# Zero-fill of the part of the first record buffer that the aliased input copy leaves free, in the sparse path's GpSimd setup

A Trainium2 kernel in raw Bass, reviewed for correctness before it was run.

## The reference

~~~python
import numpy as np
import jax
import jax.numpy as jnp
def _softmax(x, axis=-1):
    return jax.nn.softmax(x, axis=axis)
def _gelu(x):
    return jax.nn.gelu(x, approximate=True)
def _silu(x):
    return jax.nn.silu(x)
def _sigmoid(x):
    return jax.nn.sigmoid(x)
def _layernorm(x, axis=-1, eps=1e-05):
    m = jnp.mean(x, axis=axis, keepdims=True)
    v = jnp.var(x, axis=axis, keepdims=True)
    return (x - m) / jnp.sqrt(v + eps)
def _scatter_add(tgt, idx, src, axis=0):
    return tgt.at[idx].add(src)
def _segment_sum(src, seg, n):
    return jax.ops.segment_sum(src, seg, n)
kernel_name = 'mk_adj_preln_d2_adj_r2_2c888b'
def setup_inputs(seed: int=0):
    np.random.seed(seed)
    _w = jnp.asarray
    def _rec_inputs():
        import jax
        import jax.numpy as jnp
        _gk = jax.random.key(seed)
        x = -0.001003 + 1 * jax.random.normal(jax.random.fold_in(_gk, 1), (6144, 128), jnp.float32)
        _a = jax.random.bernoulli(jax.random.fold_in(_gk, 2), 0.000325521, (6144, 6144))
        adj = _a.astype(jnp.int32)
        return (x, adj)
    x, adj = _rec_inputs()
    def _L0_gnn_setup():
        import jax, jax.numpy as jnp
        import numpy as np
        M = 6144
        N = 6144
        D = 128
        TEMPERATURE = 0.07
        NEG_PAD = jnp.float32(-2 ** 32 + 1)
        key = jax.random.key(seed)
        k1, k2, k3, k4 = jax.random.split(key, 4)
        xx_anchor = jax.random.normal(k1, (M, D), dtype=jnp.float32)
        inp = jax.random.normal(k2, (N, D), dtype=jnp.float32)
        adj = (jax.random.uniform(k3, (M, N)) < 0.002).astype(jnp.int32)
        limit = jnp.sqrt(6.0 / (D + D)).astype(jnp.float32)
        weight = jax.random.uniform(k4, (D, D), minval=-limit, maxval=limit, dtype=jnp.float32)
        return {'xx_anchor': xx_anchor, 'input': inp, 'adj': adj, 'weight': weight}
    _L0_gnn_all = _L0_gnn_setup()
    _L0_gnn_in = {k: v for k, v in _L0_gnn_all.items() if k in ('input', 'weight')}
    del _L0_gnn_all
    def _L1_gnn_setup():
        import jax, jax.numpy as jnp
        import numpy as np
        N = 4096
        IN = 128
        OUT = 128
        THR = 0.0001
        ALPHA = 0.2
        NEG = -1000000000.0
        key = jax.random.key(seed)
        k1, k2, k3, k4 = jax.random.split(key, 4)
        inp = jax.random.normal(k1, (N, IN), jnp.float32)
        W = jax.random.normal(k2, (IN, OUT), jnp.float32) * (1.414 * np.sqrt(2.0 / (IN + OUT)))
        a = jax.random.normal(k3, (2 * OUT, 1), jnp.float32) * (1.414 * np.sqrt(2.0 / (2 * OUT + 1)))
        adj = jax.random.randint(k4, (N, N), 0, 2, jnp.int32)
        return {'input': inp, 'W': W, 'a': a, 'adj': adj, 'M': N}
    _L1_gnn_all = _L1_gnn_setup()
    _L1_gnn_in = {k: v for k, v in _L1_gnn_all.items() if k in ('W', 'a')}
    del _L1_gnn_all
    return {'x': x, 'adj': adj, 'L0_gnn_input': _L0_gnn_in['input'], 'L0_gnn_weight': _L0_gnn_in['weight'], 'L1_gnn_W': _L1_gnn_in['W'], 'L1_gnn_a': _L1_gnn_in['a']}
def reference(x, adj, L0_gnn_input, L0_gnn_weight, L1_gnn_W, L1_gnn_a):
    import jax
    import jax.numpy as jnp
    def _L0_gnn_ref(xx_anchor, input, adj, weight):
        import jax, jax.numpy as jnp
        import numpy as np
        M = 6144
        N = 6144
        D = 128
        TEMPERATURE = 0.07
        NEG_PAD = jnp.float32(-2 ** 32 + 1)
        anchor_adj = jnp.einsum('md,de,ne->mn', xx_anchor, weight, input)
        scores = jnp.where(adj > 0, anchor_adj, NEG_PAD)
        atten = jax.nn.softmax(scores / TEMPERATURE, axis=1)
        return atten @ input
    def _L1_gnn_ref(input, W, a, adj, M):
        import jax, jax.numpy as jnp
        import numpy as np
        N = 4096
        IN = 128
        OUT = 128
        THR = 0.0001
        ALPHA = 0.2
        NEG = -1000000000.0
        h = input @ W
        a_src = a[:OUT, 0]
        a_dst = a[OUT:, 0]
        e = jax.nn.leaky_relu((h[:M] @ a_src)[:, None] + (h @ a_dst)[None, :], negative_slope=ALPHA)
        valid = (adj[:M] > 0) & (h.sum(axis=1) != 0)[None, :]
        att = jax.nn.softmax(jnp.where(valid, e, NEG), axis=1)
        att = jnp.where(valid, att, 0.0)
        L = valid.sum(axis=1).astype(h.dtype)
        top = att.max(axis=1)
        attention = jnp.where(att >= THR, att, 0.0) * L[:, None]
        attention = jnp.where((top > THR)[:, None], attention, 0.0)
        h_prime = attention @ h
        return jax.nn.elu(h[:M] + h_prime)
    h = jnp.maximum(_layernorm(x, axis=-1), 0.0)
    x = x + _L0_gnn_ref(h, L0_gnn_input, adj, L0_gnn_weight)
    h = jnp.maximum(_layernorm(x, axis=-1), 0.0)
    x = x + _L1_gnn_ref(h, L1_gnn_W, L1_gnn_a, adj, 6144)
    return x
_drawn_inputs = setup_inputs
def setup_inputs(seed=0):
    import zlib
    import numpy as np
    out = dict(_drawn_inputs(seed))
    spreads = {}
    factors = {}
    for name, (base, spread) in spreads.items():
        noise = np.random.default_rng([zlib.crc32(name.encode()), seed]).standard_normal(out[name].shape)
        drawn = base * np.exp(spread * noise) if base else spread * noise
        out[name] = jnp.asarray(drawn.astype(out[name].dtype))
    for name, factor in factors.items():
        out[name] = (out[name] * factor).astype(out[name].dtype)
    return out
~~~

## The kernel before

This version failed with a data race:

~~~text
RaceCondition: Single-core race (core 0)
WRITE(E0) without proper synchronization with prior op WRITE(E0) which is Pool instruction #33, but this WRITE is only synchronized with Pool instructions through #25. The current op is SDMA packets on HWDGE queue of SP (qSPDynamicHW) engines 0,1,2,3,4,5,6,7,8,9,10,11,12,13,14,15 (#14 on engine 0).
Prior Instruction I-475 :  PL Memset out=[dt.float32@E0_set+6026:[[6288, 128], [1, 262]]] mode=Const constant=0 
Current Instruction I-70 :  SP DMACopy out=[dt.float32@E0_set:[[6288, 128], [1, 6144]]] in=[dt.float32@in_L0_gnn_input_set:[[6144, 128], [1, 6144]]] queue=qSPDynamicHW mode=Copy oob_is_err=True cce_op=AluOpType.bypass single_packet=False ant_dge_precooked=True  update:S[inp_loaded]+=16
~~~

Parts that the change does not touch are left out, as marked.

~~~python
import concourse.bass as bass
from concourse import mybir
import itertools
from contextlib import ExitStack
F32 = mybir.dt.float32
BF16 = mybir.dt.bfloat16
I32 = mybir.dt.int32
U32 = mybir.dt.uint32
U8 = mybir.dt.uint8
F8 = mybir.dt.float8e4
ALU = mybir.AluOpType
ACT = mybir.ActivationFunctionType
AX = mybir.AxisListType.X
P = 128
EPS = 1e-5
TEMPERATURE = 0.07
NEG_PAD = float(-2 ** 32 + 1)
NEG = -1000000000.0
THR = 0.0001
ALPHA = 0.2
RSQRT_SEED = float(0x5F3759DF)
LIMIT = 0
# ... lines 23 to 44 left out
def dense_path(nc, x, adj, inp, w0, w1, a, out):
    N, D = x.shape
    T = N // P
    C = 512
    NC = N // C
    Q = C // P
# ... lines 51 to 54 left out
    with ExitStack() as ctx:
        def sb(name, shape, dt=F32):
            return ctx.enter_context(nc.sbuf_tensor("d_" + name, shape, dt))
        def sem(name):
            return ctx.enter_context(nc.semaphore("d_" + name))
# ... lines 60 to 94 left out
        def pb(name):
            return ctx.enter_context(nc.psum_tensor("d_" + name, [P, C], F32))
# ... lines 97 to 358 left out
def fast_path(nc, x, adj, inp, w0, w1, a, out, overflow):
    N, D = x.shape
    T = N // P
    B = 4
    SIZES = [B] * (T // B)
    PART = 16
    NB = len(SIZES)
    FROM = [sum(SIZES[:b]) for b in range(NB)]
    FOLD = 512
    BLOCKS = N // FOLD
    G = 3
    THIRD = N // G
    TB = THIRD // FOLD
    RING = 4
    QUARTERS = 4
    NKEY = QUARTERS * 8
    LEVELS = 3
    SLOTS = 16
    BG = B * G
    LW = 2 * SLOTS + 1
    LP = LW + 1
    FEW = 4
    REC = D + 3
    BIAS_E = 127
    FAR = 1e30
    KEY_BITS = 9
    SMALL = 448
    PIECES = 3
    RW = PIECES * SLOTS
    GAP = 512.0
    Q = 8
    NQ = T // Q
    QG = Q * G
    PK = 3 * PIECES + 1
    inp_v = inp.rearrange("(p t) d -> p t d", p=P)
    a_v = a.rearrange("(k d) o -> d (k o)", k=2)
    tables = [nc.dram_tensor(f"table{g}", [THIRD, REC], F32, kind="Internal").ap() for g in range(G)]
# ... lines 396 to 404 left out
    with ctx:
        def sb(name, shape, dt=F32):
            return ctx.enter_context(nc.sbuf_tensor(name, shape, dt))
        def sem(name):
            return ctx.enter_context(nc.semaphore(name))
        def bank(name):
            return ctx.enter_context(nc.psum_tensor(name, [P, 512], F32))
        x_all = sb("x_all", [P, T, D])
        E0 = sb("E0", [P, T, REC])
        arena = sb("arena", [P, 2 * T * REC])
        inp_sb = E0[:].rearrange("p t c -> p (t c)")[:, 0:T * D].rearrange("p (t d) -> p t d", d=D)
        ring = arena[:, 0:RING * THIRD].bitcast(I32).rearrange("p (r c) -> p r c", r=RING)
        sign = arena[:, RING * THIRD:RING * THIRD * 3 // 2].bitcast(BF16).rearrange("p (r c) -> p r c", r=RING)
        E = [E0[:]] + [arena[:, i * T * REC:(i + 1) * T * REC].rearrange("p (t c) -> p t c", c=REC) for i in range(2)]
        X_late = arena[:, T * REC:T * REC + BG * D].rearrange("p (e d) -> p e d", d=D)
        R_all = sb("R_all", [P, T * G, P], F8)
        RT_all = sb("RT_all", [P, T * G, P], F8)
# ... lines 422 to 450 left out
        X = sb("X", [P, 2, BG, D])
# ... lines 452 to 463 left out
        sc = sb("sc", [P, B, SLOTS])
        ex = sb("ex", [P, B, SLOTS])
        mi = sb("mi", [P, B, 2])
        mi_w = sb("mi_w", [P, B, 2])
        mi3 = sb("mi3", [P, B, PIECES, 2], BF16)
        mie = sb("mie", [P, BG, 2])
        d_e = sb("d_e", [P, BG])
        x_e = sb("x_e", [P, BG])
        p_e = sb("p_e", [P, BG])
        stats = sb("stats", [P, PART, 6])
        mv = sb("mv", [P, B, 2])
        var = sb("var", [P, B])
        rstd = sb("rstd", [P, B])
        shift = sb("shift", [P, B])
        half_var = sb("half_var", [P, B])
        newton = sb("newton", [P, B])
        mv_x = sb("mv_x", [P, PART, 2])
        var_x = sb("var_x", [P, PART])
        half_x = sb("half_x", [P, PART])
        newton_x = sb("newton_x", [P, PART])
        rstd_x = sb("rstd_x", [P, T])
        shift_x = sb("shift_x", [P, T])
        hs = sb("hs", [P, 2, B, REC])
        hs_b = hs[:].rearrange("p q b c -> p (q b c)").bitcast(BF16).rearrange("p (q b c) -> p q b c", q=2, b=B)
        cap = sb("cap", [P, B])
        dst_w = sb("dst_w", [P, B])
        ident = sb("ident", [P, P])
        step_of = sb("step_of", [P, P], BF16)
        ones = sb("ones", [P, P])
        inp_sum = sb("inp_sum", [P, D])
        tri_lt = sb("tri_lt", [P, P], BF16)
        tri_le = sb("tri_le", [P, P], BF16)
        bits = sb("bits", [P, BLOCKS, P], BF16)
        key_one = sb("key_one", [P, P], BF16)
        key_add = sb("key_add", [P, FOLD], BF16)
        iota_b = sb("iota_b", [P, P], BF16)
        slot_of = sb("slot_of", [P, BG, SLOTS], BF16)
        half_c = sb("half_c", [P, 1])
        zero_c = sb("zero_c", [P, 1])
        mean_b = sb("mean_b", [P, D])
        w_sb = sb("w_sb", [P, 2, D])
        w1_t = sb("w1_t", [P, P])
        w1_s = sb("w1_s", [P, 3])
        a_sb = sb("a_sb", [P, 3])
        K = [bank("K0"), bank("K1")]
        SA, SB = bank("SA"), bank("SB")
        G0, G1 = bank("G0"), bank("G1")
        W0, W1 = bank("W0"), bank("W1")
        def spread_bank(t):
            return [G0, G1, W0, G0][t]
        def one_hot_bank(k):
            return [G1, G0][k % 2]
        adj_loaded = [sem(f"adj_loaded{i}") for i in range(RING)]
        x_loaded, w_loaded, inp_loaded = sem("x_loaded"), sem("w_loaded"), sem("inp_loaded")
        key_const, pool_const, pool_chain, chain = sem("key_const"), sem("pool_const"), sem("pool_chain"), sem("chain")
        below_r, R_made, RT_made, lists3_r = sem("below_r"), sem("R_made"), sem("RT_made"), sem("lists3_r")
        act_chain = sem("act_chain")
        wt_r, wt_kept, ws_r, mean_r, init_r = sem("wt_r"), sem("wt_kept"), sem("ws_r"), sem("mean_r"), sem("init_r")
        ws_kept, mean_kept, inp_summed, empty_r, mean_added, RT_r = (sem(s) for s in (
            "ws_kept", "mean_kept", "inp_summed", "empty_r", "mean_added", "RT_r"))
        signed, folded, keys_used = sem("signed"), sem("folded"), sem("keys_used")
        deg_r, pref_r, R_r, lists_r, lists_kept = sem("deg_r"), sem("pref_r"), sem("R_r"), sem("lists_r"), sem("lists_kept")
        idx_r = sem("idx_r")
        X_r = [sem(f"X_r{b}") for b in range(NB)]
        spread_r, spread_used = sem("spread_r"), sem("spread_used")
        so_r, rows_r, centred, ex_r, p_r, pe_r, d_r, exp_e_r, RTp_r = (sem(s) for s in (
            "so_r", "rows_r", "centred", "ex_r", "p_r", "pe_r", "d_r", "exp_e_r", "RTp_r"))
        att_r, ln_r, ln_x_r = sem("att_r"), sem("ln_r"), sem("ln_x_r")
        hid_r, hid_turned, hid_kept, h_r, h_kept, rec_r = (sem(s) for s in (
            "hid_r", "hid_turned", "hid_kept", "h_r", "h_kept", "rec_r"))
        table_stored = [sem("table_stored0"), sem("table_stored1")]
        hx_r, hx_turned, hx_kept, g_made, g_high, g3_r = (sem(s) for s in (
            "hx_r", "hx_turned", "hx_kept", "g_made", "g_high", "g3_r"))
        over_r, over_sum = sem("over_r"), sem("over_sum")
        E_r = [[sem(f"E{g}_r{i}") for i in range(NQ)] for g in range(G)]
        h2_r = [sem("h2_r0"), sem("h2_r1")]
        take_r, rows2_r, cen2, ex2_r, pk_r, shares2_r, d2_r, exp2_e_r, RTp2_r, att2_r, z_r, e_r, out_r, out_stored = (
            sem(s) for s in ("take_r", "rows2_r", "cen2", "ex2_r", "pk_r", "shares2_r", "d2_r", "exp2_e_r", "RTp2_r",
                             "att2_r", "z_r", "e_r", "out_r", "out_stored"))
        def tiles(b):
            return bass.ds(FROM[b], SIZES[b])
        def edges(b):
            return bass.ds(FROM[b] * G, SIZES[b] * G)
        def wait(eng, s, value):
            if value > 0:
                eng.wait_ge(s, value)
        def x_of(b):
            return X_late if b == NB - 1 else X[:, b % 2]
        def att_of(b):
            return {NB - 2: K[1], NB - 1: K[0]}.get(b, W1)
        def small_of(b):
            return SA[:, SMALL:SMALL + 3 * SIZES[b]]
        def cols(bank_, b):
            return bank_[:, 0:SIZES[b] * D].rearrange("p (b m) -> p b m", m=D)
        def quads(bank_):
            return bank_[:].rearrange("p (b m) -> p b m", b=B)
        X_flat = X[:].rearrange("p q e d -> p (q e d)")
        def late(start):
            return X_flat[:, start:start + B * D].rearrange("p (b d) -> p b d", d=D)
        RTp2 = [RTp[:], X_flat[:, 0:BG * P].rearrange("p (e r) -> p e r", r=P)]
        z = [late(BG * P), late(BG * P + B * D)]
        zr = [late(BG * P + 2 * B * D), hid[:]]
        h2 = [hs[:, q, :, 0:D] for q in range(2)]
        sel = [b[:, 0:QG * RW].rearrange("p (t g c s) -> p t g c s", t=Q, g=G, c=PIECES) for b in (
            g3[:].rearrange("p c b d -> p (c b d)"), below[:].rearrange("p e r -> p (e r)"))]
        cand_w = cand[:].rearrange("p b l e -> p (b l e)")
        above_w = above[:].rearrange("p g b s -> p (g b s)")
        sm = code_f[:, 112:112 + B]
        sc2, vm2, ex2 = (cand_w[:, i * Q * SLOTS:(i + 1) * Q * SLOTS].rearrange("p (t s) -> p t s", s=SLOTS)
                         for i in range(3))
        pk, pk_w = (above_w[:, i * Q * 3:(i + 1) * Q * 3].rearrange("p (t k) -> p t k", k=3) for i in range(2))
        pk3 = above_w[:, 48:48 + Q * PK // 2].bitcast(BF16).rearrange("p (t k) -> p t k", k=PK)
        u_e = above_w[:, 96:96 + QG].rearrange("p (t g) -> p t g", g=G)
        x2_e, w_e = above_w[:, 120:120 + QG], above_w[:, 144:144 + QG]
        m3 = code_f[:, 0:3 * QG].rearrange("p (e k) -> p e k", k=3)
        nval, sm2 = code_f[:, 80:80 + Q], code_f[:, 96:96 + Q]
        RPARTS = [sum((SIZES[k] * G + 3) // 4 for k in range(b)) for b in range(NB + 1)]
        def parts_of(b):
            return RPARTS[b + 1] - RPARTS[b]
        S2 = [W0, W1]
        S3 = [SA, SB]
        att2 = [K[0], K[1], G0, G1]
        def halves(j):
            return [b for b in range(NB) if FROM[b] // B == j]
        def rows4(j):
            return bass.ds(j * B, B)
        def rows8(i):
            return bass.ds(i * Q, Q)
        def edges8(i):
            return bass.ds(i * QG, QG)
        with nc.Block() as block:
            @block.sync
            def _(sp):
                def store(b):
                    sp.wait_ge(rec_r, b + 1)
                    sp.dma_start(table_of(b), hs[:, b % 2, 0:SIZES[b], :]).then_inc(table_stored[b % 2], 16)
                for n in range(NB):
                    for u in range(SIZES[n]):
                        for third in range(G):
                            load = (FROM[n] + u) * G + third
                            wait(sp, signed, load - RING + 1)
                            sp.dma_start(ring[:, load % RING, :],
                                         rows_of(adj, n)[:, u, third * THIRD:(third + 1) * THIRD]
                                         ).then_inc(adj_loaded[load % RING], 16)
                            if load == RING - 1:
                                sp.dma_start(w_sb[:, 0, :], w0).then_inc(w_loaded, 16)
                                sp.dma_start(w_sb[:, 1, :], w1).then_inc(w_loaded, 16)
                                sp.dma_start(a_sb[:, 0:2], a_v, allow_slow_non_contiguous=True).then_inc(w_loaded, 16)
                                full = (NB - 2) * B
                                sp.dma_start(x_all[:, 0:full, :].rearrange("p (b j) d -> p b j d", j=B),
                                             x[0:full * P, :].rearrange("(b p j) d -> p b j d", p=P, j=B)
                                             ).then_inc(x_loaded, 16)
                                for b in (NB - 2, NB - 1):
                                    sp.dma_start(x_all[:, tiles(b), :], rows_of(x, b)).then_inc(x_loaded, 16)
                            if load == 2 * RING - 1:
                                sp.dma_start(inp_sb, inp_v).then_inc(inp_loaded, 16)
                    if n >= 4:
                        store(n - 4)
                for b in range(NB - 4, NB):
                    store(b)
                for q in range(2):
                    sp.wait_ge(table_stored[q], 16 * len(range(q, NB, 2)))
                def own(j):
                    for b in halves(j):
                        at = FROM[b] - j * B
                        sp.dma_start(hs[:, j % 2, at:at + SIZES[b], :], table_of(b)).then_inc(h2_r[j % 2], 16)
                own(0)
                own(1)
                for j in range(T // B):
                    if j + 2 < T // B:
                        sp.wait_ge(z_r, j + 1)
                        own(j + 2)
                    sp.wait_ge(out_r, j + 1)
                    for b in halves(j):
                        sp.dma_start(rows_of(out, b), x_all[:, tiles(b), :]).then_inc(out_stored, 16)
                sp.wait_ge(out_stored, 16 * NB)
            @block.gpsimd
            def _(pool):
                link = Chain(pool, pool_chain)
                pool.memset(half_c[:], -0.5)
                pool.memset(bits[:], 0.0)
                pool.memset(key_one[:], 0.0)
                link(pool.memset(key_add[:], 0.0))
                for b in range(BLOCKS):
                    last = pool.affine_select(out=bits[:, b, :], in_=bits[:, b, :], compare_op=ALU.not_equal,
                                       fill=float(FOLD // 2 << b), base=0, pattern=[[-1, P]], channel_multiplier=1)
                link(last)
                link(pool.memset(key_one[0:1, :], 1.0))
                link(pool.memset(key_one[32:33, :], 1.0))
                link(pool.memset(key_add[0:1, :], float(FOLD // 2 << BLOCKS)))
                pool.iota(key_add[32:33, :], pattern=[[1, FOLD]], base=-(FOLD // 2), channel_multiplier=0,
                          allow_small_or_imprecise_dtypes=True).then_inc(key_const, 1)
                pool.wait_ge(key_const, 1)
                pool.memset(ident[:], 0.0)
                pool.memset(tri_lt[:], 1.0)
                pool.memset(tri_le[:], 1.0)
                pool.memset(ones[:], 1.0)
                pool.memset(a_sb[:, 2:3], 1.0)
                pool.memset(cum[:, G, :], 0.0)
                pool.memset(X[:], 0.0)
                pool.memset(E0[:, (T * D) // REC:T, :], 0.0)
                pool.memset(arena[:, RING * THIRD * 3 // 2:2 * T * REC], 0.0)
                pool.memset(hs[:], 0.0)
                pool.memset(step_of[:], 0.0)
                link(pool.memset(zero_c[:], 0.0))
                pool.affine_select(out=ident[:], in_=ident[:], compare_op=ALU.not_equal, fill=1.0, base=0,
                                   pattern=[[-1, P]], channel_multiplier=1)
                link(pool.affine_select(out=step_of[:], in_=step_of[:], compare_op=ALU.not_equal, fill=1.0, base=0,
                                        pattern=[[-1, P]], channel_multiplier=1))
                pool.affine_select(out=step_of[:], in_=step_of[:], compare_op=ALU.not_equal, fill=-1.0, base=1,
                                   pattern=[[-1, P]], channel_multiplier=1)
                pool.affine_select(out=tri_lt[:], in_=tri_lt[:], compare_op=ALU.is_gt, fill=0.0, base=0,
                                   pattern=[[1, P]], channel_multiplier=-1)
                pool.affine_select(out=tri_le[:], in_=tri_le[:], compare_op=ALU.is_ge, fill=0.0, base=0,
                                   pattern=[[1, P]], channel_multiplier=-1)
                pool.iota(iota_b[:], pattern=[[1, P]], base=0, channel_multiplier=0,
                          allow_small_or_imprecise_dtypes=True)
                pool.iota(slot_of[:], pattern=[[0, BG], [-1, SLOTS]], base=0, channel_multiplier=1,
                          allow_small_or_imprecise_dtypes=True).then_inc(pool_const, 1)
                pool.wait_ge(pool_const, 1)
                link.reset()
                def neighbours(b, first, last):
                    pool.wait_ge(idx_r, b + 1)
                    if b < NB - 1:
                        wait(pool, att_r, b - 1)
                    for e in range(first, last):
                        at = FROM[b] * G + e
                        pool.indirect_dma_start(
                            out=x_of(b)[:, e, :], out_offset=None, in_=inp,
                            in_offset=bass.IndirectOffsetOnAxis(ap=idx_all[:, at:at + 1], axis=0),
                            bounds_check=N - 1, oob_is_err=False
                        ).then_inc(X_r[b], 16)
                def scale_mean(b):
                    if b == 0:
                        pool.wait_ge(mean_kept, 1)
                    pool.wait_ge(empty_r, b + 1)
                    size = SIZES[b]
                    link(pool.tensor_tensor(mean_w[:, 0:size], mean_b[:].unsqueeze(1).broadcast_to([P, size, D]),
                                            empty_all[:, tiles(b)].unsqueeze(2).broadcast_to([P, size, D]), ALU.mult))
                def add_mean(b):
                    pool.wait_ge(hx_r, b + 1)
                    pool.tensor_tensor(x_all[:, tiles(b), :], x_all[:, tiles(b), :], mean_w[:, 0:SIZES[b]], ALU.add
                                       ).then_inc(mean_added, 1)
                    pool.wait_ge(mean_added, b + 1)
                def pause():
                    for _ in range(2):
                        link(pool.memset(mean_w[:], 0.0))
                def records(g, first, last):
                    for t in range(first, last):
                        pool.indirect_dma_start(
                            out=E[g][:, t, :], out_offset=None, in_=tables[g],
                            in_offset=bass.IndirectOffsetOnAxis(ap=idx_near[:, t, g:g + 1], axis=0),
                            bounds_check=THIRD - 1, oob_is_err=False
                        ).then_inc(E_r[g][t // Q], 16)
                        if t % FEW == FEW - 1:
                            pause()
                def third_stored(g):
                    for q in range(2):
                        pool.wait_ge(table_stored[q], 16 * len(range(q, last_of(g) + 1, 2)))
                EARLY = 8
                for n in range(1, NB):
                    neighbours(n - 1, 0, BG // 2)
                    if n >= 2:
                        scale_mean(n - 2)
                        add_mean(n - 2)
                    neighbours(n - 1, BG // 2, BG)
                    if n == EARLY:
                        pool.wait_ge(inp_summed, 1)
                        third_stored(0)
                    if n >= EARLY:
                        for k in range(3):
                            first = 12 * (n - EARLY) + 4 * k
                            if first + 4 <= FROM[n]:
                                pool.wait_ge(folded, min((FROM[n] + SIZES[n]) * G + 2 * k + 2, T * G))
                                records(0, first, first + 4)
                pool.wait_ge(folded, T * G)
                scale_mean(NB - 2)
                add_mean(NB - 2)
                third_stored(1)
                records(1, 0, 2 * Q)
                neighbours(NB - 1, 0, BG // 2)
                scale_mean(NB - 1)
                add_mean(NB - 1)
                neighbours(NB - 1, BG // 2, BG)
                records(1, 2 * Q, 5 * Q)
                records(0, FROM[NB - 1], T)
                third_stored(2)
                records(2, 0, 2 * Q)
                records(1, 5 * Q, T)
                records(2, 2 * Q, T)
            @block.scalar
            def _(act):
                link = Chain(act, act_chain)
                act.wait_ge(key_const, 1)
                def convert(n, c):
                    load = FROM[n] * G + c
                    act.wait_ge(adj_loaded[load % RING], (load // RING + 1) * 16)
                    wait(act, folded, load - RING + 1)
                    nc.scalar.activation(sign[:, load % RING, :], ring[:, load % RING, :], ACT.Sign, bias=half_c[:],
                                         scale=1.0).then_inc(signed, 1)
                def hidden_x(b):
                    act.wait_ge(ln_x_r, (FROM[b] + SIZES[b] - 1) // PART + 1)
                    wait(act, hx_turned, b)
                    for t in range(SIZES[b]):
                        tile = FROM[b] + t
                        last = nc.scalar.activation(hx[:, t, :], x_all[:, tile, :], ACT.Relu,
                                                    bias=shift_x[:, tile:tile + 1], scale=rstd_x[:, tile:tile + 1])
                    last.then_inc(hx_r, 1)
                def keep_turned_x(b):
                    act.wait_ge(hx_turned, b + 1)
                    wait(act, g_made, b)
                    nc.scalar.copy(hx_t[:, 0:SIZES[b]], cols(W0, b)).then_inc(hx_kept, 1)
                def keep_high(b):
                    act.wait_ge(g_made, b + 1)
                    wait(act, spread_r, FROM[b])
                    nc.scalar.copy(g3[:, 0, 0:SIZES[b]], cols(W0, b)).then_inc(g_high, 1)
                def keep_R(b):
                    for i in range(0, SIZES[b] * G, 4):
                        width = min(4, SIZES[b] * G - i)
                        act.wait_ge(R_made, RPARTS[b] + i // 4 + 1)
                        nc.scalar.copy(R_all[:, bass.ds(FROM[b] * G + i, width), :],
                                       one_hot_bank(i // 4)[:, 0:width * P].rearrange("p (e r) -> p e r", r=P),
                                       saturate=False).then_inc(R_r, 1)
                def keep_RT(b):
                    for i in range(0, SIZES[b] * G, 4):
                        width = min(4, SIZES[b] * G - i)
                        act.wait_ge(RT_made, RPARTS[b] + i // 4 + 1)
                        nc.scalar.copy(RT_all[:, bass.ds(FROM[b] * G + i, width), :],
                                       one_hot_bank(parts_of(b) + i // 4)[:, 0:width * P].rearrange("p (e r) -> p e r", r=P),
                                       saturate=False).then_inc(RT_r, 1)
                def keep_h(b):
                    act.wait_ge(h_r, b + 1)
                    wait(act, table_stored[b % 2], 16 * (b // 2))
                    nc.scalar.copy(hs[:, b % 2, 0:SIZES[b], 0:D], cols(W1, b)).then_inc(h_kept, 1)
                def exponent(b):
                    act.wait_ge(centred, b + 1)
                    nc.scalar.activation(ex[:, 0:SIZES[b]], sc[:, 0:SIZES[b]], ACT.Exp, bias=zero_c[:],
                                         scale=1.0 / TEMPERATURE).then_inc(ex_r, 1)
                def exponent_of_edges(b):
                    act.wait_ge(d_r, b + 1)
                    nc.scalar.activation(x_e[:, 0:SIZES[b] * G], d_e[:, 0:SIZES[b] * G], ACT.Exp, bias=zero_c[:],
                                         scale=1.0 / TEMPERATURE).then_inc(exp_e_r, 1)
                def hidden(b):
                    act.wait_ge(ln_r, b + 1)
                    wait(act, hid_turned, b)
                    for t in range(SIZES[b]):
                        last = nc.scalar.activation(hid[:, t, :], x_all[:, FROM[b] + t, :], ACT.Relu,
                                                    bias=shift[:, t:t + 1], scale=rstd[:, t:t + 1])
                    last.then_inc(hid_r, 1)
                def keep_turned(b):
                    act.wait_ge(hid_turned, b + 1)
                    wait(act, h_r, b)
                    nc.scalar.copy(hid_t[:, 0:SIZES[b]], cols(W1, b)).then_inc(hid_kept, 1)
                for n in range(NB + 5):
                    b1, b2, b3, b4 = n - 1, n - 2, n - 3, n - 4
                    loads = iter(range(SIZES[n] * G if n < NB else 0))
                    def more(count):
                        for c in itertools.islice(loads, count):
                            convert(n, c)
                    if 0 <= b3 < NB:
                        exponent(b3)
                    more(1)
                    if 0 <= b4 < NB:
                        hidden(b4)
                    more(2)
                    if 0 <= b3 < NB:
                        exponent_of_edges(b3)
                    if 0 <= b4 < NB:
                        keep_turned(b4)
                    more(1)
                    if 0 <= b1 < NB:
                        hidden_x(b1)
                    if 0 <= b4 < NB:
                        keep_h(b4)
                    if 0 <= b2 < NB:
                        keep_high(b2)
                    more(6)
                    if 0 <= b1 < NB:
                        keep_R(b1)
                    more(1)
                    if 0 <= b1 < NB:
                        keep_RT(b1)
                        keep_turned_x(b1)
                    more(1)
                    if n == 0:
                        act.wait_ge(wt_r, 1)
                        nc.scalar.copy(w1_t[:], W0[:, 0:P]).then_inc(wt_kept, 1)
                        act.wait_ge(ws_r, 1)
                        nc.scalar.copy(w1_s[:], W0[:, P:P + 3]).then_inc(ws_kept, 1)
                    if n == 1:
                        act.wait_ge(mean_r, 1)
                        nc.scalar.mul(mean_b[:], W1[:, 0:D], 1.0 / N).then_inc(mean_kept, 1)
                def elu_parts(j):
                    act.wait_ge(z_r, j + 1)
                    link(nc.scalar.activation(zr[j % 2], z[j % 2], ACT.Relu, bias=zero_c[:], scale=-1.0))
                    nc.scalar.activation(zr[j % 2], zr[j % 2], ACT.Exp, bias=zero_c[:], scale=-1.0).then_inc(e_r, 1)
                def exponent2(i):
                    act.wait_ge(cen2, i + 1)
                    nc.scalar.activation(ex2, sc2, ACT.Exp, bias=zero_c[:], scale=1.0).then_inc(ex2_r, 1)
                def exponent2_of_edges(i):
                    act.wait_ge(d2_r, i + 1)
# ... lines 865 to 1422 left out
def build(nc, *args):
    with nc.sbuf_tensor("overflow", [P, 1], I32) as overflow:
# ... lines 1425 to 1429 left out
INPUTS = ["x", "adj", "L0_gnn_input", "L0_gnn_weight", "L1_gnn_W", "L1_gnn_a"]
def kernel(**inputs):
# ... lines 1432 to 1436 left out
    for name in INPUTS:
        array = np.ascontiguousarray(inputs[name])
        arrays["in_" + name] = array
        args.append(nc.dram_tensor("in_" + name, array.shape, mybir.dt.from_np(array.dtype), kind="ExternalInput").ap())
    out = nc.dram_tensor("out_x", arrays["in_x"].shape, F32, kind="ExternalOutput").ap()
# ... lines 1442 to 1445 left out
~~~

## The change

`E0` first holds a full copy of the layer-0 input for its column mean, and later receives the gathered records of the first third. The copy fills 6144 of the 6288 floats in each partition, so the rest must be zeroed: a skipped gather row must still leave finite bytes behind. The change addresses `E0` as a flat row, so that the zero-fill starts exactly where the input copy ends and needs no ordering against its DMA.

~~~diff
--- before.py
+++ after.py
@@ -660,9 +660,9 @@
                 pool.memset(ones[:], 1.0)
                 pool.memset(a_sb[:, 2:3], 1.0)
                 pool.memset(cum[:, G, :], 0.0)
                 pool.memset(X[:], 0.0)
-                pool.memset(E0[:, (T * D) // REC:T, :], 0.0)
+                pool.memset(E0[:].rearrange("p t c -> p (t c)")[:, T * D:T * REC], 0.0)
                 pool.memset(arena[:, RING * THIRD * 3 // 2:2 * T * REC], 0.0)
                 pool.memset(hs[:], 0.0)
                 pool.memset(step_of[:], 0.0)
                 link(pool.memset(zero_c[:], 0.0))
~~~

## The check

The check is the build for the chip, then a run in the instruction-level simulator with its race detector on. The run must end, and the outputs must be finite and agree with the reference within bounds. The ways it can end:

A. it passes
B. a data race: two accesses to the same memory (SBUF, PSUM or DRAM) that nothing orders, a PSUM bank conflict among them
C. a semaphore race: a wait that different increments can meet, or an increment or clear that is not ordered with a wait and can change what the wait sees
D. deadlock or hang: instructions wait on each other for ever, whether the build finds the cycle, the simulator stops, or the run times out
E. NaN or inf turns up in an output or on the way
F. wrong values: finite, but they differ from the reference by more than the check allows
G. a read of memory that was never written or still holds another tile's data, or an access out of bounds
H. the build refuses the kernel: no space, an operand or instruction that the hardware rules do not allow, or a check of the builder such as low-precision accumulation
I. the chip stops the program with an error

## The review, before the run

**The reported overlap.** T = 48, D = 128 and REC = 131, so a partition of `E0` holds 6288 floats and `inp_sb` covers 0..6143. The old slice started at row 6144 // 131 = 46, which is float 6026, so 118 floats lay under the input DMA. That DMA waits only for `signed` >= 4. Of Pool's semaphores ScalarE has by then passed only `key_const`, so the later Pool memsets are not ordered before it. The new slice `[:, T * D:T * REC]` is 6144..6287. It shares no element with the DMA and leaves no gap. The rearrangement is the one `inp_sb` already uses.

**Other unordered setup memsets.**
- The `arena` memset starts at 4 * 2048 * 3 / 2 = 12288. `ring` ends at 8192 and `sign` at 12288, so they are disjoint.
- `a_sb[:, 2:3]` is disjoint from the DMA into `a_sb[:, 0:2]`.
- SP loads neither `X` nor `hs` during setup. Pool's gathers into `X` follow `link(pool.memset(zero_c[:], 0.0))` and the `pool_const` wait. Each Q7 core runs its share in order, so that completion covers the earlier memsets.

**Second use of E0.** `records(0, ...)` overwrites `inp_sb`. Before the first call Pool runs `pool.wait_ge(inp_summed, 1)`, and the sum must itself follow `inp_loaded`. That orders SP's write, the reader and the gathers. The tail memset precedes the gathers on Pool behind the same link. Rows 46 and 47 straddle or lie in the zeroed tail, and no gather reaches them before setup is over.

**Gather counts.** For n = 8..11 the `first` values run 0, 4, ..., 40. The last, 40 + 4 = 44, equals `FROM[11]`, so it is allowed; 44 + 4 is not, and rows 44..47 come from `records(0, FROM[NB - 1], T)`. Each row is gathered once, so each `E_r[0][i]` reaches 8 * 16 = 128. The test `first + 4 <= FROM[n]` matches the `idx_r` >= n wait in `neighbours(n - 1, ...)`.

**Table order.** Four blocks fill one third. The first third needs two stores on each `table_stored` semaphore, both issued by SP trip 7. `keep_h` waits for the older store of the same parity, so two stores on one semaphore are not in flight together.

**Deadlock.** At n = 8 Pool waits for `folded` at 110, 112 and 114. Those loads belong to ScalarE trip 9, whose visible waits, apart from those of its own loads in `convert`, concern blocks up to 8; gathers through block 7 are already issued. At n = 11 the wait is capped at 144. No cycle shows in the visible engines.

**Arena reuse.** `records(1, ...)` and `X_late` start after `folded` reaches T * G. `X_late` occupies 6288..7823, outside `E[1]`. `records(2, ...)` overwrites it only after `third_stored(2)`, which follows the last block's store.

**Uninitialised reads.** All of `E0` is written: 6144 floats by the input and 144 by zeros. `E[1]` and `E[2]` inherit adjacency integers, sign values and the zeroed tail.

**Least trusted place: the stale contents of E0.** A tile and third has about 85 edges in 128 partitions, so roughly 43 gather rows would be skipped if empty entries are out of bounds, and would keep input floats. As fp32 these are finite and harmless under zero one-hot weights. However, `hs_b` and `dst_w` suggest that the record tail carries bf16 pieces. The low half of a random fp32 has an all-ones bf16 exponent once in 256, and NaN times zero is NaN.

If the hidden consumer multiplies those pieces without a mask, NaN appears. The consumer is not shown. Keeping input data under part of the record storage looks like a settled choice here, since only the uncovered tails are zeroed. This suspicion is weighed as unlikely, not closed.

Chances: A 0.62, B 0.10, C 0.02, D 0.04, E 0.13, F 0.05, G 0.02, H 0.01, I 0.01.

Forecast: A.

## The result

The version produced NaN or inf.

~~~text
NonfiniteError: E0 has 80 nan elements, 0.16276041666666669%
~~~

## The repair

A later version passed the same check. Against the failing version:

~~~diff
--- before.py
+++ after.py
@@ -711,49 +711,54 @@
                 def records(g, first, last):
                     for t in range(first, last):
                         pool.indirect_dma_start(
                             out=E[g][:, t, :], out_offset=None, in_=tables[g],
                             in_offset=bass.IndirectOffsetOnAxis(ap=idx_near[:, t, g:g + 1], axis=0),
                             bounds_check=THIRD - 1, oob_is_err=False
                         ).then_inc(E_r[g][t // Q], 16)
                         if t % FEW == FEW - 1:
                             pause()
+                def no_record(g):
+                    link(pool.memset(E[g][:, :, D:REC], 0.0))
                 def third_stored(g):
                     for q in range(2):
                         pool.wait_ge(table_stored[q], 16 * len(range(q, last_of(g) + 1, 2)))
                 EARLY = 8
                 for n in range(1, NB):
                     neighbours(n - 1, 0, BG // 2)
                     if n >= 2:
                         scale_mean(n - 2)
                         add_mean(n - 2)
                     neighbours(n - 1, BG // 2, BG)
                     if n == EARLY:
                         pool.wait_ge(inp_summed, 1)
                         third_stored(0)
+                        no_record(0)
                     if n >= EARLY:
                         for k in range(3):
                             first = 12 * (n - EARLY) + 4 * k
                             if first + 4 <= FROM[n]:
                                 pool.wait_ge(folded, min((FROM[n] + SIZES[n]) * G + 2 * k + 2, T * G))
                                 records(0, first, first + 4)
                 pool.wait_ge(folded, T * G)
                 scale_mean(NB - 2)
                 add_mean(NB - 2)
                 third_stored(1)
+                no_record(1)
                 records(1, 0, 2 * Q)
                 neighbours(NB - 1, 0, BG // 2)
                 scale_mean(NB - 1)
                 add_mean(NB - 1)
                 neighbours(NB - 1, BG // 2, BG)
                 records(1, 2 * Q, 5 * Q)
                 records(0, FROM[NB - 1], T)
                 third_stored(2)
+                no_record(2)
                 records(2, 0, 2 * Q)
                 records(1, 5 * Q, T)
                 records(2, 2 * Q, T)
             @block.scalar
             def _(act):
                 link = Chain(act, act_chain)
                 act.wait_ge(key_const, 1)
                 def convert(n, c):
                     load = FROM[n] * G + c
~~~

## Which parts matter

Each of these was run through the same check:

- only the part of the repair at lines 720 to 720 (from `def third_stored(g):`) of the failing version: produced NaN or inf, as before
- the repair without its part at lines 733 to 733 (from `if n >= EARLY:`) of the failing version: produced NaN or inf, as before
- the repair without its part at lines 743 to 743 (from `records(1, 0, 2 * Q)`) of the failing version: passed the check
- the repair without its part at lines 751 to 751 (from `records(2, 0, 2 * Q)`) of the failing version: passed the check

## Why

**The fault.** The tails of gather rows that are skipped in `E0` still hold input floats, and these bits are not all finite in the dtype in which the tails are later read.

`inp_sb` covers floats 0..6143 of each partition of `E0`. A record is `REC` = 131 floats, so row t starts at 131t and its last three floats sit at 131t + 128..130. For t = 45 the tail ends at 6025. For t = 46 it is 6154..6156, past the input copy. Rows 0 to 45 therefore have tails over input data, and the setup zero-fill reaches only rows 46 and 47.

`records(0, ...)` gathers with `bounds_check=THIRD - 1, oob_is_err=False`, so an out-of-bounds index leaves its row as it was. The expected load of a tile and third is 0.000325521 * 128 * 2048, about 85 edges for 128 partitions. If unused entries are out of bounds, about 43 rows per gather keep the old floats.

**From there to the message.** The inputs are finite as fp32, so if stale input floats are the source, the NaN comes from reading their bits at a narrower width. `hs_b` already views whole records as `BF16`. The low half of an arbitrary fp32 has an all-ones bf16 exponent about once in 256.

The tool's figures fit this: 80 / 0.0016276041666666669 = 49152 = 128 * 8 * 48. That matches 128 partitions, `Q` = 8 tiles and `RW` = `PIECES * SLOTS` = 48. A read of three pieces broadcast over 16 slots has that size, and 80 = 5 * 16 would be five bad pieces. This reading is an inference; the message does not name the instruction.

**What the changed line did.** It removed the reported overlap of 118 floats with the input DMA. It did not create the stale tails: the old slice also left the tails of rows 0 to 45 uncovered. The race stopped that version first; its NaN behaviour was not run.

**The repair.** `no_record(0)`, which runs `link(pool.memset(E[g][:, :, D:REC], 0.0))`, is the cure. It runs after `pool.wait_ge(inp_summed, 1)`, so the input copy is no longer needed, and before the first gather into `E[0]`. A gathered row overwrites the zeros; a skipped row keeps them.

Since gathered rows end up the same in both versions, the NaN must have been in what the gather left alone. Leaving this call out brings the NaN back, and the definition of `no_record` alone changes nothing, since nothing calls it. This makes the tails of skipped rows in `E0` zero for any input and does not merely silence the check. Columns 0:`D` of skipped rows 0 to 45 still hold finite fp32 input.

Neither `no_record(1)` nor `no_record(2)` is needed by itself for this check: the repair passed with either one left out. Leaving out both was not run. `E[1]` lies over `ring`, whose words come from `adj`, drawn as 0 or 1.

`E[2]` is less clear. `X_late` starts at the same float, 6288, and receives gathered input floats up to 7823. Its tails could hold the same kind of bits, and the passing run without that call covers only the inputs it used.

**Not settled.** The evidence does not show which instruction read the NaN, which group of eight tiles it was, or whether the value would have reached the output.

## On a chip

The code implies that the same stale bits would lie in the skipped rows on a chip, and a consumer that multiplies them by a zero weight and sums would turn NaN into wrong output; a consumer that masks by selection would not. Which of the two applies is not settled by any run above, so harm is possible but not shown. This rests on the code, not on a skill page.

## The review in hindsight

The review named the cause as its least trusted place, with the right mechanism: skipped gather rows, input floats under the record tails, a bf16 reading of a low half. It then chose A and gave E only 0.13.

The step that went wrong is "Keeping input data under part of the record storage looks like a settled choice here, since only the uncovered tails are zeroed." That took the layout as evidence of its own safety. Nothing in the printed code closed the suspicion, and the review left it open.

The review also stopped its arithmetic one step early. It had 43 skipped rows per gather and a rate of one in 256. Over the 46 rows with uncovered tails that is about 1,980 skipped tails, or seven to eight non-finite patterns for each low half read per tail. If low halves of the tails are read as bf16, a clean run is improbable. `hs_b` over the whole record, `mi3` in `BF16` and the `PIECES` dimension of `sel` all pointed to such a read.

It tied the failure to a consumer that "multiplies those pieces without a mask", but the tool names `E0` itself. The check asks for finite values on the way as well as in the output.

One smaller gap: the list of what `E[2]` inherits omits the input floats of `X_late`, which the review placed at the same address a few lines earlier. Its account of the removed overlap holds.

## What to carry to other kernels

When a bounds-checked gather may skip rows, find out what each skipped row held before, and in which dtype it will be read. Finite fp32 data need not be finite filler for bf16 fields: an arbitrary low half is inf or NaN about once in 256. Multiply that rate by the number of skipped fields before calling it unlikely. A change that cures a race can uncover a fault that was there all along, so check what the zero-fill must achieve as well as what it must not overlap.
